# A change to a kernel

A Trainium2 kernel in raw Bass. Each change is traced through the code before it is run; then its result is given, and at the end why.

## The inputs

The reference program's inputs, by name, type and shape:

~~~text
x: float32 [6250, 256]
src: int32 [200000]
dst: int32 [200000]
L0_gnn_Wk: float32 [256, 256]
L0_gnn_bk: float32 [256]
L0_gnn_Wq: float32 [256, 256]
L0_gnn_bq: float32 [256]
L0_gnn_Wv: float32 [256, 256]
L0_gnn_bv: float32 [256]
L0_gnn_Wa: float32 [256, 256]
L0_gnn_ba: float32 [256]
L0_gnn_rel_att: float32 [8, 32, 32]
L0_gnn_rel_msg: float32 [8, 32, 32]
L0_gnn_rel_pri: float32 [8]
L0_gnn_skip: float32 []
L0_mix_kln_weight: float32 [8, 1, 32]
L0_mix_kln_bias: float32 [8, 1, 32]
L0_mix_vln_weight: float32 [8, 1, 32]
L0_mix_vln_bias: float32 [8, 1, 32]
L0_ffn_Wg: float32 [256, 8]
L0_ffn_bg: float32 [8]
L0_ffn_W1: float32 [8, 256, 1024]
L0_ffn_b1: float32 [8, 1024]
L0_ffn_W2: float32 [8, 1024, 256]
L0_ffn_b2: float32 [8, 256]
~~~

## The kernel

This version passes the check below. Parts that the changes do not touch are left out, as marked.

~~~python
from contextlib import ExitStack
import concourse.bass as bass
from concourse import mybir
F32 = mybir.dt.float32
I32 = mybir.dt.int32
U32 = mybir.dt.uint32
ALU = mybir.AluOpType
ACT = mybir.ActivationFunctionType
X = mybir.AxisListType.X
P = 128
N = 6250
E = 200000
D = 256
H = 8
DK = D // H
HALVES = D // P
NT = 50
RT = -(-N // P)
NP = NT * P
SLOTS = 8
GROUPS = 8
FAST = SLOTS * GROUPS
UNROLL = 3
BLOCKS = 13
EROWS = BLOCKS * P
SCHED = 512
SKIP = 65536.0
PASSES = -(-RT * GROUPS // UNROLL)
NEG = -1.0e30
LN_EPS = 1e-5
NE = 8
HID = 1024
HC = HID // P
TOK = 2 * P
PJ = 9
ATT = 30
SPL = 12
FFN = 12
def bcast(ap, dims):
    return ap.to_broadcast(dims)
def build(nc, a, out):
    kvd = nc.dram_tensor("kv_table", (NP, 2 * D), F32, kind="Internal").ap()
    xntd = nc.dram_tensor("xn_transposed", (NT, P, D), F32, kind="Internal").ap()
    aggd = nc.dram_tensor("aggregated", (NT, P, D), F32, kind="Internal").ap()
    rpd = nc.dram_tensor("row_pointers", ((NT + 1) * P, 1), I32, kind="Internal").ap()
    schedd = nc.dram_tensor("schedule", (SCHED, 1), I32, kind="Internal").ap()
    with ExitStack() as root:
        root.enter_context(nc.allow_non_contiguous_dma(reason="columns of a few thousand entries, once"))
        def sb(ctx, name, shape, dt=F32):
            return ctx.enter_context(nc.sbuf_tensor(name, shape, dt))
        def pb(ctx, name, shape, dt=F32):
            return ctx.enter_context(nc.psum_tensor(name, shape, dt))
        def sem(name):
            return root.enter_context(nc.semaphore(name))
        ident = sb(root, "ident", [P, P])
        ones = sb(root, "ones", [P, P])
        a_fold = sb(root, "a_fold", [P, HALVES, D])
        mix_w = sb(root, "mix_w", [P, HALVES, P])
        aba = sb(root, "aba", [P, D])
# ... lines 60 to 77 left out
        bias = sb(pro, "bias", [P, 3 * D])
# ... lines 79 to 175 left out
        w1 = sb(root, "w1", [P, NE, HALVES, HID])
        w2 = sb(root, "w2", [P, NE, HC, D])
        wg = sb(root, "wg", [P, HALVES, NE])
        b1 = sb(root, "b1", [P, NE * HC])
        b1r = sb(root, "b1r", [NE * HC, P])
        b2 = sb(root, "b2", [NE, D])
        bgb = sb(root, "bgb", [P, NE])
        iotae = sb(root, "iotae", [P, NE])
        fx = sb(root, "fx", [P, 2, D])
        fxnt = sb(root, "fxnt", [P, 2, HALVES, P])
        fagg = sb(root, "fagg", [P, 2, D])
        faggt = sb(root, "faggt", [P, 2, HALVES, P])
        x2 = sb(root, "x2", [P, 2, D])
        x3 = sb(root, "x3", [P, 2, D])
        x3t = sb(root, "x3t", [P, HALVES, TOK])
        fst = sb(root, "fst", [P, 2, 6])
        fmv = sb(root, "fmv", [P, 2, 2])
        frs = sb(root, "frs", [P, 2, 1])
        lg = sb(root, "lg", [P, 2, NE])
        top = sb(root, "top", [P, 2, 8])
        topi = sb(root, "topi", [P, 2, 8], U32)
        topf = sb(root, "topf", [P, 2, 8])
        gw = sb(root, "gw", [P, 2, 4])
        wd = sb(root, "wd", [P, 2, NE])
        wd2 = sb(root, "wd2", [P, 2, NE])
        wdt = sb(root, "wdt", [NE, 2, P])
        hid = sb(root, "hid", [P, 2, HC, TOK])
        ffn_ps = ExitStack()
        ps_h = pb(ffn_ps, "ps_h", [P, 4, 2, TOK])
        ps_y = pb(ffn_ps, "ps_y", [P, 2, 2, D])
        ps_a = pb(ffn_ps, "ps_a", [P, 2, D])
        ps_b = pb(ffn_ps, "ps_b", [P, 512])
        names = """pool_const w_in small_in first_in dve_pre dve_prj dve_att dve_pjl dve_attl dve_spt dve_spl dve_ffl ffn_step dve_step act_pre pe_pre
# ... lines 209 to 213 left out
            w_ffn w_ffns fx_in fagg_in fxn_in agt_ps agt_sb res_ps var2 std2 x3_ready x3_ps x3_sb gate_ps gate_d gate_e gate_n wd_ready wdt_ps wdt_sb
            b2_ps h_ps h_sb y_ps y_used out_ready outd in_free b1_ps ffn_const""".split()
        S = {n: sem(n) for n in names}
# ... lines 217 to 220 left out
        def chain(eng, s, i=0, per=0, first=0):
            n = [0]
            def link(ins, carry=False):
                n[0] += 1
                ins.then_inc(s, 1)
                eng.wait_ge(s, i * per + first + n[0])
                if carry:
                    eng.sem_inc(S["dve_step"], 1)
            link.n = n
            return link
# ... lines 231 to 233 left out
        def gather(pool, dst_ap, table, idx_ap, bound, s):
            pool.indirect_dma_start(out=dst_ap, out_offset=None, in_=table,
                                    in_offset=bass.IndirectOffsetOnAxis(ap=idx_ap, axis=0),
                                    bounds_check=bound, oob_is_err=False).then_inc(s, 16)
        def pool_wait(pool, s, value):
            pool.wait_ge(s, value)
            pool.sem_inc(S["pool_step"], 1)
        @block.sync
        def _(sp):
# ... lines 243 to 279 left out
            sp.sem_inc(S["agg_ready"], 1)
            sp.dma_start(wg[:, :, :], a["L0_ffn_Wg"].rearrange("(c p) n -> p c n", p=P)).then_inc(S["w_ffns"], 16)
            sp.dma_start(b1r[:, :], a["L0_ffn_b1"].rearrange("e (c p) -> (e c) p", p=P)).then_inc(S["w_ffns"], 16)
            sp.dma_start(b2[:, :], a["L0_ffn_b2"]).then_inc(S["w_ffns"], 16)
            sp.dma_start(bgb[:, :], a["L0_ffn_bg"].partition_broadcast(P)).then_inc(S["w_ffns"], 16)
            for e in range(NE):
                sp.dma_start(w1[:, e], a["L0_ffn_W1"][e].rearrange("(c p) n -> p c n", p=P)).then_inc(S["w_ffn"], 16)
                sp.dma_start(w2[:, e], a["L0_ffn_W2"][e].rearrange("(c p) n -> p c n", p=P)).then_inc(S["w_ffn"], 16)
            sp.sem_inc(S["x2_free"], 1)
            def load(i):
                sp.dma_start(fagg[:, :, :], aggd[bass.ds(2 * i, 2)].rearrange("t p f -> p t f")).then_inc(S["fx_in"], 16)
                sp.dma_start(fxnt[:, :, :, :], xntd[bass.ds(2 * i, 2)].rearrange("t p (c f) -> p t c f", c=HALVES))\
                    .then_inc(S["fx_in"], 16)
                sp.dma_start(fx[:, :, :], a["x"][bass.ds(2 * i * P, TOK), :].rearrange("(t p) f -> p t f", p=P))\
                    .then_inc(S["fx_in"], 16)
            def store(i):
                sp.wait_ge(S["out_ready"], i + 1)
                sp.dma_start(out[bass.ds(2 * i * P, TOK), :].rearrange("(t p) f -> p t f", p=P), x2[:, :, :])\
                    .then_inc(S["outd"], 16)
                sp.wait_ge(S["outd"], 16 * i + 16)
                sp.sem_inc(S["x2_free"], 1)
            load(0)
            with sp.Fori(0, NT // 2 - 1) as i:
                sp.wait_ge(S["in_free"], i + 1)
                load(i + 1)
                store(i)
            store(NT // 2 - 1)
            sp.wait_ge(S["outd"], 16 * (NT // 2))
        @block.gpsimd
        def _(pool):
            g = nc.gpsimd
            g.memset(ident[:, :], 0.0).then_inc(S["pool_const"], 1)
            g.memset(ones[:, :], 1.0).then_inc(S["pool_const"], 1)
            g.memset(rel[:, :, :, :], 0.0).then_inc(S["pool_const"], 1)
# ... lines 314 to 375 left out
            g.iota(topi[:, 0, :], [[1, NE]], base=0, channel_multiplier=0).then_inc(S["ffn_const"], 1)
        @block.tensor
        def _(pe):
# ... lines 379 to 409 left out
            nc.tensor.transpose(ps_small[0:NT, 0:P], deg_f[:, :], ident[:, :]).then_inc(S["pe_pre"], 1)
# ... lines 411 to 467 left out
            pe.wait_ge(S["agg_ready"], 1)
            pe.wait_ge(S["w_ffns"], 64)
            nc.tensor.transpose(ps_b[:, 0:NE * HC], b1r[:, :], ident[0:NE * HC, 0:NE * HC]).then_inc(S["b1_ps"], 1)
            pe.wait_ge(S["w_ffn"], 16 * 2 * NE)
            pe.wait_ge(S["ffn_const"], 2)
            with pe.Fori(0, NT // 2) as i:
                pe.wait_ge(S["fx_in"], 48 * i + 48)
                pe.wait_ge(S["ffn_step"], i + 1)
                for b in range(2):
                    for c in range(HALVES):
                        ins = nc.tensor.transpose(ps_a[:, b, c * P:(c + 1) * P], fagg[:, b, c * P:(c + 1) * P], ident[:, :])
                ins.then_inc(S["agt_ps"], 1)
                pe.wait_ge(S["agt_sb"], i + 1)
                for b in range(2):
                    for c in range(HALVES):
                        mm(ps_a[:, b, :], faggt[:, b, c, :], a_fold[:, c, :], start=(c == 0), stop=False, skip_group_check=True)
                    for c in range(HALVES):
                        ins = mm(ps_a[:, b, c * P:(c + 1) * P], fxnt[:, b, c, :], mix_w[:, c, :], start=False,
                                 stop=(c == 1), skip_group_check=True)
                ins.then_inc(S["res_ps"], 1)
                pe.wait_ge(S["x3_ready"], i + 1)
                for b in range(2):
                    for c in range(HALVES):
                        ins = nc.tensor.transpose(ps_a[:, c, b * P:(b + 1) * P], x3[:, b, c * P:(c + 1) * P], ident[:, :])
                ins.then_inc(S["x3_ps"], 1)
                pe.wait_ge(S["x3_sb"], i + 1)
                for b in range(2):
                    for c in range(HALVES):
                        ins = mm(ps_b[:, 64 + b * NE:64 + (b + 1) * NE], x3t[:, c, b * P:(b + 1) * P], wg[:, c, :],
                                 start=(c == 0), stop=(c == HALVES - 1), skip_group_check=True)
                ins.then_inc(S["gate_ps"], 1)
                def up(e):
                    for q in range(HC // 2):
                        pe.wait_ge(S["h_sb"], 32 * i + 4 * e + q + 1)
                        for j in range(2):
                            c0 = (2 * q + j) * P
                            for c in range(HALVES):
                                ins = mm(ps_h[:, q, j, :], w1[:, e, c, c0:c0 + P], x3t[:, c, :],
                                         start=(c == 0), stop=(c == HALVES - 1), skip_group_check=True)
                        ins.then_inc(S["h_ps"], 1)
                def down(e):
                    pe.wait_ge(S["h_sb"], 32 * i + 4 * (e + 1) + 4)
                    pe.wait_ge(S["y_used"], 8 * i + e + 1)
                    for b in range(2):
                        for c in range(HC):
                            ins = mm(ps_y[:, e % 2, b, :], hid[:, e % 2, c, b * P:(b + 1) * P], w2[:, e, c, :],
                                     start=(c == 0), stop=(c == HC - 1))
                    ins.then_inc(S["y_ps"], 1)
                up(0)
                for e in range(1, NE):
                    up(e)
                    down(e - 1)
                down(NE - 1)
                pe.wait_ge(S["wd_ready"], i + 1)
                for b in range(2):
                    ins = nc.tensor.transpose(ps_b[0:NE, 128 + b * P:128 + (b + 1) * P], wd[:, b, :], ident[:, :])
                ins.then_inc(S["wdt_ps"], 1)
                pe.wait_ge(S["wdt_sb"], i + 1)
                for b in range(2):
                    ins = mm(ps_a[:, b, :], wdt[:, b, :], b2[:, :], start=True, stop=True)
                ins.then_inc(S["b2_ps"], 1)
        @block.scalar
        def _(act):
# ... lines 531 to 573 left out
            act.wait_ge(S["agg_ready"], 1)
            act.wait_ge(S["b1_ps"], 1)
            ac(b1[:, :], ps_b[:, 0:NE * HC], ACT.Copy).then_inc(S["ffn_const"], 1)
            act.wait_ge(S["ffn_const"], 2)
            act.sem_inc(S["h_sb"], 4)
            with act.Fori(0, NT // 2) as i:
                act.wait_ge(S["agt_ps"], i + 1)
                ac(faggt[:, :, :, :], ps_a[:, :, :].rearrange("p b (c f) -> p b c f", c=HALVES), ACT.Copy).then_inc(S["agt_sb"], 1)
                act.wait_ge(S["var2"], i + 1)
                ac(frs[:, :, :], fmv[:, :, 1:2], ACT.Sqrt, bias=eps_ln).then_inc(S["std2"], 1)
                act.wait_ge(S["x3_ps"], i + 1)
                ac(x3t[:, :, :], ps_a[:, :, :], ACT.Copy).then_inc(S["x3_sb"], 1)
                act.wait_ge(S["gate_d"], i + 1)
                ac(gw[:, :, 1:2], gw[:, :, 0:1], ACT.Exp).then_inc(S["gate_e"], 1)
                for e in range(NE):
                    for q in range(HC // 2):
                        act.wait_ge(S["h_ps"], 32 * i + 4 * e + q + 1)
                        if e > 1:
                            act.wait_ge(S["y_ps"], 8 * i + e - 1)
                        for j in range(2):
                            c = 2 * q + j
                            ins = ac(hid[:, e % 2, c, :], ps_h[:, q, j, :], ACT.Gelu, bias=b1[:, e * HC + c:e * HC + c + 1])
                        ins.then_inc(S["h_sb"], 1)
                act.wait_ge(S["wdt_ps"], i + 1)
                ac(wdt[:, :, :], ps_b[0:NE, 128:128 + 2 * P].rearrange("p (b f) -> p b f", b=2), ACT.Copy).then_inc(S["wdt_sb"], 1)
        @block.vector
        def _(dve):
# ... lines 601 to 625 left out
            v.tensor_copy(a_fold[:, :, :], ps_small[:, :].rearrange("p (c n) -> p c n", c=HALVES)).then_inc(S["dve_pre"], 1)
# ... lines 627 to 754 left out
            def column(tab, t, w):
                return tab[:, bass.ds(t, 1), :].rearrange("p a f -> p (a f)")
            def e3(k):
                return ex[k][:, :].rearrange("p (s h) -> p s h", s=SLOTS)
            def heads(ap):
                return ap.rearrange("p (h d) -> p h d", h=H)
# ... lines 761 to 763 left out
            def scores(k):
                return red(ex[k][:, :], prod[:, :].rearrange("p (a d) -> p a d", d=DK), X, ALU.add)
            def mask(k, neg):
                return tt(e3(k), e3(k), bcast(neg.unsqueeze(2), [P, SLOTS, H]), ALU.add)
            def minus_max(k):
                return red(hneg[k][:, :], e3(k).rearrange("p s h -> p h s"), X, ALU.max, negate=True)
            def running(k, t):
                return tt(nmax[k][:, :], hneg[k][:, :], column(m_tab, t, H), ALU.min)
# ... lines 772 to 791 left out
            def tile_of(place):
                return place // GROUPS
# ... lines 794 to 895 left out
            dve.wait_ge(S["ffn_const"], 2)
            dve.wait_ge(S["w_ffns"], 64)
            link(v.tensor_copy(iotae[:, :], topi[:, 0, :]))
            dve.sem_inc(S["y_used"], 2)
            dve.sem_inc(S["ffn_step"], 1)
            with dve.Fori(0, NT // 2) as i:
                ln = chain(dve, S["dve_ffl"], i, FFN)
                dve.wait_ge(S["res_ps"], i + 1)
                dve.wait_ge(S["fx_in"], 48 * i + 48)
                dve.wait_ge(S["x2_free"], i + 1)
                ln(tt(x2[:, :, :], ps_a[:, :, :], fx[:, :, :], ALU.add))
                dve.sem_inc(S["in_free"], 1)
                ln(tt(x2[:, :, :], x2[:, :, :], bcast(aba[:, :].unsqueeze(1), [P, 2, D]), ALU.add))
                for b in pairs:
                    ins = v.bn_stats(fst[:, b, :], x2[:, b, :])
                ln(ins, carry=True)
                v.bn_aggr(fmv[:, 0, :], fst[:, 0, :])
                v.bn_aggr(fmv[:, 1, :], fst[:, 1, :]).then_inc(S["var2"], 1)
                dve.wait_ge(S["std2"], i + 1)
                ln(v.reciprocal(frs[:, :, :], frs[:, :, :]))
                for b in pairs:
                    ins = ts(x3[:, b, :], x2[:, b, :], fmv[:, b, 0:1], frs[:, b, :], ALU.subtract, ALU.mult)
                ins.then_inc(S["x3_ready"], 1)
                dve.wait_ge(S["gate_ps"], i + 1)
                ln(tt(lg[:, :, :], ps_b[:, 64:64 + 2 * NE].rearrange("p (b e) -> p b e", b=2),
                      bcast(bgb[:, :].unsqueeze(1), [P, 2, NE]), ALU.add), carry=True)
                for b in pairs:
                    ins = v.max(top[:, b, :], lg[:, b, :])
                ln(ins, carry=True)
                for b in pairs:
                    v.max_index(topi[:, b, :], top[:, b, :], lg[:, b, :])
                tt(gw[:, :, 0:1], top[:, :, 1:2], top[:, :, 0:1], ALU.subtract).then_inc(S["gate_d"], 1)
                dve.wait_ge(S["gate_d"], i + 1)
                ln(v.tensor_copy(topf[:, :, :], topi[:, :, :]))
                dve.wait_ge(S["gate_e"], i + 1)
                ln(ts(gw[:, :, 2:3], gw[:, :, 1:2], 1.0, None, ALU.add))
                ln(v.reciprocal(gw[:, :, 3:4], gw[:, :, 2:3]))
                ln(tt(gw[:, :, 2:3], gw[:, :, 1:2], gw[:, :, 3:4], ALU.mult))
                for b in pairs:
                    ts(wd[:, b, :], iotae[:, :], topf[:, b, 0:1], gw[:, b, 3:4], ALU.is_equal, ALU.mult)
                    ins = ts(wd2[:, b, :], iotae[:, :], topf[:, b, 1:2], gw[:, b, 2:3], ALU.is_equal, ALU.mult)
                ln(ins)
                tt(wd[:, :, :], wd[:, :, :], wd2[:, :, :], ALU.add).then_inc(S["wd_ready"], 1)
                dve.wait_ge(S["wd_ready"], i + 1)
                for e in range(NE):
                    dve.wait_ge(S["y_ps"], 8 * i + e + 1)
                    for b in pairs:
                        ins = stt(x2[:, b, :], ps_y[:, e % 2, b, :], wd[:, b, e:e + 1], x2[:, b, :], ALU.mult, ALU.add)
                    ins.then_inc(S["y_used"], 1)
                    dve.wait_ge(S["y_used"], 8 * i + e + 3)
                dve.wait_ge(S["b2_ps"], i + 1)
                ln(tt(x2[:, :, :], x2[:, :, :], ps_a[:, :, :], ALU.add))
                dve.sem_inc(S["out_ready"], 1)
                dve.sem_inc(S["ffn_step"], 1)
                assert ln.n[0] == FFN, ln.n[0]
def kernel(**inputs):
    import numpy as np
    import concourse.bacc as bacc
    from concourse.bass_utils import run_bass_kernel_spmd as run
    nc = bacc.Bacc("TRN2", target_bir_lowering=False, num_devices=1)
    arrays = {k: np.ascontiguousarray(v) for k, v in inputs.items()}
    arrays["x"] = np.concatenate([arrays["x"], np.zeros((NP - N, D), arrays["x"].dtype)])
    arrays["src"] = np.concatenate([arrays["src"], np.zeros(FAST, arrays["src"].dtype)]).reshape(-1, 1)
    arrays["dst"] = np.concatenate([arrays["dst"], np.full(EROWS * P - E, 1 << 20, arrays["dst"].dtype)]).reshape(EROWS, P)
    for k in arrays:
        if "ln_" in k:
            arrays[k] = arrays[k].reshape(-1)
    arrays["L0_gnn_skip"] = arrays["L0_gnn_skip"].reshape(1)
    dram = {k: nc.dram_tensor(k, v.shape, mybir.dt.from_np(v.dtype), kind="ExternalInput").ap() for k, v in arrays.items()}
    out = nc.dram_tensor("out", (NP, D), F32, kind="ExternalOutput").ap()
    build(nc, dram, out)
    r = run(nc, [arrays], core_ids=[0])
    return r.results[0]["out"][:N]
~~~

## The check

Each version is built for the chip and then run in the instruction-level simulator with its race detector on. The run must end, and the outputs must be finite and agree with the reference within bounds. A version can fail by a data race, a semaphore race, a deadlock, NaN or inf, wrong values, a read of memory that it has not written, or a refusal by the build. The simulator fills memory that was never written with NaN and refuses most reads of bytes that still belong to an earlier tile.

## Change 1, to the kernel above

~~~diff
--- before.py
+++ after.py
@@ -32,10 +32,15 @@
 HID = 1024
 HC = HID // P
 TOK = 2 * P
+NB = 5
+CAP = NP
+LEAST = -(-2 * NP // TOK)
+MOST = LEAST + NE
+TABLE = 64
 PJ = 9
 ATT = 30
 SPL = 12
-FFN = 12
+RTL = 18
 def bcast(ap, dims):
     return ap.to_broadcast(dims)
 def build(nc, a, out):
@@ -43,6 +48,9 @@
     xntd = nc.dram_tensor("xn_transposed", (NT, P, D), F32, kind="Internal").ap()
     aggd = nc.dram_tensor("aggregated", (NT, P, D), F32, kind="Internal").ap()
     rpd = nc.dram_tensor("row_pointers", ((NT + 1) * P, 1), I32, kind="Internal").ap()
+    x2d = nc.dram_tensor("residual", (NP, D), F32, kind="Internal").ap()
+    xsd = nc.dram_tensor("routed_rows", (NE * CAP + TOK, D), F32, kind="Internal").ap()
+    ysd = nc.dram_tensor("expert_rows", (MOST * TOK, D), F32, kind="Internal").ap()
     schedd = nc.dram_tensor("schedule", (SCHED, 1), I32, kind="Internal").ap()
     with ExitStack() as root:
         root.enter_context(nc.allow_non_contiguous_dma(reason="columns of a few thousand entries, once"))
@@ -178,41 +186,73 @@
         wg = sb(root, "wg", [P, HALVES, NE])
         b1 = sb(root, "b1", [P, NE * HC])
         b1r = sb(root, "b1r", [NE * HC, P])
-        b2 = sb(root, "b2", [NE, D])
+        b2b = sb(root, "b2b", [P, NE, D])
         bgb = sb(root, "bgb", [P, NE])
+        iota_i = sb(root, "iota_i", [P, NE], I32)
         iotae = sb(root, "iotae", [P, NE])
-        fx = sb(root, "fx", [P, 2, D])
-        fxnt = sb(root, "fxnt", [P, 2, HALVES, P])
-        fagg = sb(root, "fagg", [P, 2, D])
-        faggt = sb(root, "faggt", [P, 2, HALVES, P])
-        x2 = sb(root, "x2", [P, 2, D])
-        x3 = sb(root, "x3", [P, 2, D])
-        x3t = sb(root, "x3t", [P, HALVES, TOK])
-        fst = sb(root, "fst", [P, 2, 6])
-        fmv = sb(root, "fmv", [P, 2, 2])
-        frs = sb(root, "frs", [P, 2, 1])
-        lg = sb(root, "lg", [P, 2, NE])
-        top = sb(root, "top", [P, 2, 8])
-        topi = sb(root, "topi", [P, 2, 8], U32)
-        topf = sb(root, "topf", [P, 2, 8])
-        gw = sb(root, "gw", [P, 2, 4])
-        wd = sb(root, "wd", [P, 2, NE])
-        wd2 = sb(root, "wd2", [P, 2, NE])
-        wdt = sb(root, "wdt", [NE, 2, P])
-        hid = sb(root, "hid", [P, 2, HC, TOK])
-        ffn_ps = ExitStack()
-        ps_h = pb(ffn_ps, "ps_h", [P, 4, 2, TOK])
-        ps_y = pb(ffn_ps, "ps_y", [P, 2, 2, D])
-        ps_a = pb(ffn_ps, "ps_a", [P, 2, D])
-        ps_b = pb(ffn_ps, "ps_b", [P, 512])
-        names = """pool_const w_in small_in first_in dve_pre dve_prj dve_att dve_pjl dve_attl dve_spt dve_spl dve_ffl ffn_step dve_step act_pre pe_pre
+        region = sb(root, "region", [P, NE])
+        below = sb(root, "below", [P, P])
+        zrows = sb(root, "zrows", [P, 2, D])
+        route_w = sb(root, "route_w", [P, NT, 2])
+        rows_y = sb(root, "rows_y", [P, NT * 2])
+        route_r = sb(root, "route_r", [P, NT, 2], I32)
+        base = sb(root, "base", [P, NE])
+        route_f = sb(root, "route_f", [P, 2, NT * 2])
+        tf = sb(root, "tf", [P, 5, NE])
+        ti = sb(root, "ti", [P, 4, NE], I32)
+        fpos_ei = sb(root, "fpos_ei", [1, TABLE], I32)
+        frow = sb(root, "frow", [1, 3, TABLE])
+        trow = sb(root, "trow", [1, TABLE], I32)
+        rt = ExitStack()
+        fx = sb(rt, "fx", [P, NB, D])
+        fxnt = sb(rt, "fxnt", [P, NB, HALVES, P])
+        fagg = sb(rt, "fagg", [P, NB, D])
+        faggt = sb(rt, "faggt", [P, NB, HALVES, P])
+        x2 = sb(rt, "x2", [P, NB, D])
+        x3 = sb(rt, "x3", [P, NB, D])
+        x3t = sb(rt, "x3t", [P, NB, HALVES, P])
+        fst = sb(rt, "fst", [P, NB, 6])
+        fmv = sb(rt, "fmv", [P, NB, 2])
+        frs = sb(rt, "frs", [P, NB, 1])
+        lg = sb(rt, "lg", [P, NB, NE])
+        top = sb(rt, "top", [P, NB, 8])
+        topi = sb(rt, "topi", [P, NB, 8], U32)
+        topf = sb(rt, "topf", [P, NB, 8])
+        gw = sb(rt, "gw", [P, NB, 4])
+        pick = sb(rt, "pick", [P, 2, NB, NE])
+        both = sb(rt, "both", [P, NB, NE])
+        posn = sb(rt, "posn", [P, NB, NE])
+        prow = sb(rt, "prow", [P, 2, NB, NE])
+        rowf = sb(rt, "rowf", [P, 2, NB])
+        rowi = sb(rt, "rowi", [P, 2, NB], I32)
+        rt_ps = ExitStack()
+        ps_r = pb(rt_ps, "ps_r", [P, NB + 1, D])
+        ps_t2 = pb(rt_ps, "ps_t2", [P, NB + 1, D])
+        ps_b = pb(rt_ps, "ps_b", [P, 512])
+        rt_ps.close()
+        rt.close()
+        xp = ExitStack()
+        xs = sb(xp, "xs", [P, 2, D])
+        xst = sb(xp, "xst", [P, HALVES, TOK])
+        hid = sb(xp, "hid", [P, HC, TOK])
+        yst = sb(xp, "yst", [P, 2, D])
+        xp_ps = ExitStack()
+        ps_h = pb(xp_ps, "ps_h", [P, 4, 2, TOK])
+        ps_y = pb(xp_ps, "ps_y", [P, 2, 512])
+        ps_x = pb(xp_ps, "ps_x", [P, 2, D])
+        xp_ps.close()
+        xp.close()
+        cidx = [sb(root, f"cidx{b}", [P, 2], I32) for b in range(2)]
+        cy = [sb(root, f"cy{b}", [P, 2, D]) for b in range(2)]
+        cx = [sb(root, f"cx{b}", [P, D]) for b in range(2)]
+        names = """pool_const w_in small_in first_in dve_pre dve_prj dve_att dve_pjl dve_attl dve_spt dve_spl dve_rtl dve_cbl c_free0 c_free1 cx_in0 cx_in1 cy_in0 cy_in1 cr0 cr1 out0 out1 dve_step act_pre pe_pre
             block_ready rows_in start_ready start_out end_in window_in sched_ready sched_out sched_in prep_done
             tables_ready pool_step pool_ready
             xnt_ready kvst_ready st_free xnt_out kv_out x2_free x_in0 x_in1 x_free var_ready std_ready xn_ready xt_ps hss_ready hstd_ready
             nh_ready proj_ps gram_ps x_loaded prj_stored gram_done mix_ready
             va_ready vb_ready half_summed summed o_idx o_winin o_kvidx o_gath o_sready o_pready o_vready o_sum att_done agg_out agg_ready left
-            w_ffn w_ffns fx_in fagg_in fxn_in agt_ps agt_sb res_ps var2 std2 x3_ready x3_ps x3_sb gate_ps gate_d gate_e gate_n wd_ready wdt_ps wdt_sb
-            b2_ps h_ps h_sb y_ps y_used out_ready outd in_free b1_ps ffn_const""".split()
+            w_ffn w_ffns fx_in in_free agt_ps agt_sb res_ps var2 std2 x3_ready x3_ps x3_sb gate_ps gate_d gate_e both_ready rank_ps rows_ready scattered x2_ready x2_out route_done scat_free
+            tab_ready dve_tab zero_out xs_in xs_free xs_ps xs_sb h_ps h_sb hid_done y_ps y_used y_ready y_out y_free experts_done cx_in cidx_ready cy_in out_ready outd b1_ps b1_sb ffn_const""".split()
         S = {n: sem(n) for n in names}
         idx_ready = [sem(f"idx_ready{k}") for k in range(UNROLL)]
         gathered = [sem(f"gathered{k}") for k in range(UNROLL)]
@@ -280,31 +320,63 @@
             sp.sem_inc(S["agg_ready"], 1)
             sp.dma_start(wg[:, :, :], a["L0_ffn_Wg"].rearrange("(c p) n -> p c n", p=P)).then_inc(S["w_ffns"], 16)
             sp.dma_start(b1r[:, :], a["L0_ffn_b1"].rearrange("e (c p) -> (e c) p", p=P)).then_inc(S["w_ffns"], 16)
-            sp.dma_start(b2[:, :], a["L0_ffn_b2"]).then_inc(S["w_ffns"], 16)
             sp.dma_start(bgb[:, :], a["L0_ffn_bg"].partition_broadcast(P)).then_inc(S["w_ffns"], 16)
+            sp.dma_start(b2b[:, :, :], a["L0_ffn_b2"].partition_broadcast(P)).then_inc(S["w_ffns"], 16)
+            def load(i):
+                sp.dma_start(fagg[:, :, :], aggd[bass.ds(NB * i, NB)].rearrange("t p f -> p t f")).then_inc(S["fx_in"], 16)
+                sp.dma_start(fxnt[:, :, :, :], xntd[bass.ds(NB * i, NB)].rearrange("t p (c f) -> p t c f", c=HALVES))\
+                    .then_inc(S["fx_in"], 16)
+                sp.dma_start(fx[:, :, :], a["x"][bass.ds(NB * P * i, NB * P), :].rearrange("(t p) f -> p t f", p=P))\
+                    .then_inc(S["fx_in"], 16)
+            def store(i):
+                sp.wait_ge(S["x2_ready"], i + 1)
+                sp.dma_start(x2d[bass.ds(NB * P * i, NB * P), :].rearrange("(t p) f -> p t f", p=P), x2[:, :, :])\
+                    .then_inc(S["x2_out"], 16)
+                sp.wait_ge(S["x2_out"], 16 * i + 16)
+                sp.sem_inc(S["x2_free"], 1)
+            sp.sem_inc(S["x2_free"], 1)
+            load(0)
             for e in range(NE):
                 sp.dma_start(w1[:, e], a["L0_ffn_W1"][e].rearrange("(c p) n -> p c n", p=P)).then_inc(S["w_ffn"], 16)
                 sp.dma_start(w2[:, e], a["L0_ffn_W2"][e].rearrange("(c p) n -> p c n", p=P)).then_inc(S["w_ffn"], 16)
-            sp.sem_inc(S["x2_free"], 1)
-            def load(i):
-                sp.dma_start(fagg[:, :, :], aggd[bass.ds(2 * i, 2)].rearrange("t p f -> p t f")).then_inc(S["fx_in"], 16)
-                sp.dma_start(fxnt[:, :, :, :], xntd[bass.ds(2 * i, 2)].rearrange("t p (c f) -> p t c f", c=HALVES))\
-                    .then_inc(S["fx_in"], 16)
-                sp.dma_start(fx[:, :, :], a["x"][bass.ds(2 * i * P, TOK), :].rearrange("(t p) f -> p t f", p=P))\
-                    .then_inc(S["fx_in"], 16)
-            def store(i):
-                sp.wait_ge(S["out_ready"], i + 1)
-                sp.dma_start(out[bass.ds(2 * i * P, TOK), :].rearrange("(t p) f -> p t f", p=P), x2[:, :, :])\
-                    .then_inc(S["outd"], 16)
-                sp.wait_ge(S["outd"], 16 * i + 16)
-                sp.sem_inc(S["x2_free"], 1)
-            load(0)
-            with sp.Fori(0, NT // 2 - 1) as i:
+            with sp.Fori(0, NT // NB - 1) as i:
                 sp.wait_ge(S["in_free"], i + 1)
                 load(i + 1)
                 store(i)
-            store(NT // 2 - 1)
-            sp.wait_ge(S["outd"], 16 * (NT // 2))
+            store(NT // NB - 1)
+            sp.wait_ge(S["tab_ready"], 1)
+            for e in range(NE):
+                row = sp.value_load(ti[0:1, 2, e:e + 1], min_val=0, max_val=NE * CAP)
+                sp.dma_start(xsd[bass.ds(row, TOK), :].rearrange("(b p) f -> p b f", p=P), zrows[:, :, :])\
+                    .then_inc(S["zero_out"], 16)
+            for t in range(LEAST, MOST):
+                sp.dma_start(ysd[t * TOK:(t + 1) * TOK, :].rearrange("(b p) f -> p b f", p=P), zrows[:, :, :])\
+                    .then_inc(S["zero_out"], 16)
+            sp.wait_ge(S["zero_out"], 16 * (NE + MOST - LEAST))
+            sp.wait_ge(S["route_done"], 3)
+            def tile_row(f):
+                return sp.value_load(trow[0:1, bass.ds(f, 1)], min_val=0, max_val=NE * CAP - TOK)
+            def load_rows(f):
+                sp.wait_ge(S["xs_free"], f + 1)
+                sp.dma_start(xs[:, :, :], xsd[bass.ds(tile_row(f), TOK), :].rearrange("(b p) f -> p b f", p=P))\
+                    .then_inc(S["xs_in"], 16)
+            tiles = sp.value_load(ti[0:1, 3, 0:1], min_val=NE, max_val=MOST)
+            sp.sem_inc(S["y_free"], 1)
+            load_rows(0)
+            with sp.Fori(0, tiles) as f:
+                load_rows(f + 1)
+                sp.wait_ge(S["y_ready"], f + 1)
+                sp.dma_start(ysd[bass.ds(f * TOK, TOK), :].rearrange("(b p) f -> p b f", p=P), yst[:, :, :])\
+                    .then_inc(S["y_out"], 16)
+                sp.wait_ge(S["y_out"], 16 * f + 16)
+                sp.sem_inc(S["y_free"], 1)
+            sp.sem_inc(S["experts_done"], 1)
+            with sp.Fori(0, NT // 2) as i:
+                for b in range(2):
+                    sp.wait_ge(S[f"c_free{b}"], i + 1)
+                    sp.dma_start(cx[b][:, :], x2d[bass.ds((2 * i + b) * P, P), :]).then_inc(S[f"cx_in{b}"], 16)
+            sp.wait_ge(S["out0"], 16 * (NT // 2))
+            sp.wait_ge(S["out1"], 16 * (NT // 2))
         @block.gpsimd
         def _(pool):
             g = nc.gpsimd
@@ -373,7 +445,30 @@
                             gather(pool, kv[0][:, s, :], kvd, idx[0][:, s:s + 1], N - 1, S["o_gath"])
             pool.sem_inc(S["left"], 1)
             pool.wait_ge(S["agg_ready"], 1)
-            g.iota(topi[:, 0, :], [[1, NE]], base=0, channel_multiplier=0).then_inc(S["ffn_const"], 1)
+            g.iota(iota_i[:, :], [[1, NE]], base=0, channel_multiplier=0).then_inc(S["ffn_const"], 1)
+            g.iota(fpos_ei[:, :], [[1, TABLE]], base=0, channel_multiplier=0).then_inc(S["ffn_const"], 1)
+            g.memset(zrows[:, :, :], 0.0).then_inc(S["ffn_const"], 1)
+            g.memset(below[:, :], 1.0).then_inc(S["ffn_const"], 1)
+            pool.wait_ge(S["ffn_const"], 4)
+            g.affine_select(out=below[:, :], in_=below[:, :], compare_op=ALU.is_ge, fill=0.0, base=-1,
+                            pattern=[[1, P]], channel_multiplier=-1).then_inc(S["ffn_const"], 1)
+            pool.sem_inc(S["scat_free"], 1)
+            with pool.Fori(0, NT // NB) as i:
+                pool_wait(pool, S["rows_ready"], i + 1)
+                for b in range(NB):
+                    for j in range(2):
+                        pool.indirect_dma_start(out=xsd, out_offset=bass.IndirectOffsetOnAxis(ap=rowi[:, j, b:b + 1], axis=0),
+                                                in_=x3[:, b, :], in_offset=None, bounds_check=NE * CAP - 1,
+                                                oob_is_err=False).then_inc(S["scattered"], 16)
+                pool_wait(pool, S["scattered"], 32 * NB * i + 32 * NB)
+                pool.sem_inc(S["scat_free"], 1)
+            pool.sem_inc(S["route_done"], 1)
+            pool.wait_ge(S["experts_done"], 1)
+            with pool.Fori(0, NT // 2) as i:
+                for b in range(2):
+                    pool_wait(pool, S["cidx_ready"], 2 * i + b + 1)
+                    for j in range(2):
+                        gather(pool, cy[b][:, j, :], ysd, cidx[b][:, j:j + 1], MOST * TOK - 1, S[f"cy_in{b}"])
         @block.tensor
         def _(pe):
             mm = nc.tensor.matmul
@@ -468,64 +563,70 @@
             pe.wait_ge(S["agg_ready"], 1)
             pe.wait_ge(S["w_ffns"], 64)
             nc.tensor.transpose(ps_b[:, 0:NE * HC], b1r[:, :], ident[0:NE * HC, 0:NE * HC]).then_inc(S["b1_ps"], 1)
-            pe.wait_ge(S["w_ffn"], 16 * 2 * NE)
-            pe.wait_ge(S["ffn_const"], 2)
-            with pe.Fori(0, NT // 2) as i:
+            pe.wait_ge(S["ffn_const"], 5)
+            pe.wait_ge(S["b1_sb"], 1)
+            with pe.Fori(0, NT // NB) as i:
                 pe.wait_ge(S["fx_in"], 48 * i + 48)
-                pe.wait_ge(S["ffn_step"], i + 1)
-                for b in range(2):
+                for b in range(NB):
                     for c in range(HALVES):
-                        ins = nc.tensor.transpose(ps_a[:, b, c * P:(c + 1) * P], fagg[:, b, c * P:(c + 1) * P], ident[:, :])
+                        ins = nc.tensor.transpose(ps_t2[:, b, c * P:(c + 1) * P], fagg[:, b, c * P:(c + 1) * P], ident[:, :])
                 ins.then_inc(S["agt_ps"], 1)
                 pe.wait_ge(S["agt_sb"], i + 1)
-                for b in range(2):
+                for b in range(NB):
                     for c in range(HALVES):
-                        mm(ps_a[:, b, :], faggt[:, b, c, :], a_fold[:, c, :], start=(c == 0), stop=False, skip_group_check=True)
+                        mm(ps_r[:, b, :], faggt[:, b, c, :], a_fold[:, c, :], start=(c == 0), stop=False, skip_group_check=True)
                     for c in range(HALVES):
-                        ins = mm(ps_a[:, b, c * P:(c + 1) * P], fxnt[:, b, c, :], mix_w[:, c, :], start=False,
+                        ins = mm(ps_r[:, b, c * P:(c + 1) * P], fxnt[:, b, c, :], mix_w[:, c, :], start=False,
                                  stop=(c == 1), skip_group_check=True)
                 ins.then_inc(S["res_ps"], 1)
                 pe.wait_ge(S["x3_ready"], i + 1)
-                for b in range(2):
+                for b in range(NB):
                     for c in range(HALVES):
-                        ins = nc.tensor.transpose(ps_a[:, c, b * P:(b + 1) * P], x3[:, b, c * P:(c + 1) * P], ident[:, :])
+                        ins = nc.tensor.transpose(ps_t2[:, b, c * P:(c + 1) * P], x3[:, b, c * P:(c + 1) * P], ident[:, :])
                 ins.then_inc(S["x3_ps"], 1)
                 pe.wait_ge(S["x3_sb"], i + 1)
-                for b in range(2):
+                for b in range(NB):
                     for c in range(HALVES):
-                        ins = mm(ps_b[:, 64 + b * NE:64 + (b + 1) * NE], x3t[:, c, b * P:(b + 1) * P], wg[:, c, :],
+                        ins = mm(ps_b[:, b * NE:(b + 1) * NE], x3t[:, b, c, :], wg[:, c, :],
                                  start=(c == 0), stop=(c == HALVES - 1), skip_group_check=True)
                 ins.then_inc(S["gate_ps"], 1)
-                def up(e):
+                pe.wait_ge(S["both_ready"], i + 1)
+                sel = both[:, :, :].rearrange("p b e -> p (b e)")
+                mm(ps_b[:, 64:64 + NB * NE], below[:, :], sel, start=True, stop=True)
+                mm(ps_b[:, 128:128 + NB * NE], ones[:, :], sel, start=True, stop=True).then_inc(S["rank_ps"], 1)
+            pe.sem_inc(S["route_done"], 1)
+            pe.wait_ge(S["tab_ready"], 1)
+            pe.wait_ge(S["w_ffn"], 16 * 2 * NE)
+            pe.sem_inc(S["xs_free"], 1)
+            def turn(f):
+                pe.wait_ge(S["xs_in"], 16 * f + 16)
+                for b in range(2):
+                    for c in range(HALVES):
+                        ins = nc.tensor.transpose(ps_x[:, c, b * P:(b + 1) * P], xs[:, b, c * P:(c + 1) * P], ident[:, :])
+                ins.then_inc(S["xs_ps"], 1)
+            turn(0)
+            for e in range(NE):
+                n = pe.value_load(ti[0:1, 0, e:e + 1], min_val=1, max_val=CAP // TOK)
+                n0 = pe.value_load(ti[0:1, 1, e:e + 1], min_val=0, max_val=TABLE - 1)
+                with pe.Fori(0, n) as i:
+                    f = n0 + i
+                    pe.wait_ge(S["xs_sb"], f + 1)
                     for q in range(HC // 2):
-                        pe.wait_ge(S["h_sb"], 32 * i + 4 * e + q + 1)
+                        pe.wait_ge(S["h_sb"], 4 * f + q + 1)
                         for j in range(2):
                             c0 = (2 * q + j) * P
                             for c in range(HALVES):
-                                ins = mm(ps_h[:, q, j, :], w1[:, e, c, c0:c0 + P], x3t[:, c, :],
+                                ins = mm(ps_h[:, q, j, :], w1[:, e, c, c0:c0 + P], xst[:, c, :],
                                          start=(c == 0), stop=(c == HALVES - 1), skip_group_check=True)
                         ins.then_inc(S["h_ps"], 1)
-                def down(e):
-                    pe.wait_ge(S["h_sb"], 32 * i + 4 * (e + 1) + 4)
-                    pe.wait_ge(S["y_used"], 8 * i + e + 1)
+                    turn(f + 1)
+                    pe.wait_ge(S["h_sb"], 4 * f + 8)
                     for b in range(2):
+                        pe.wait_ge(S["y_used"], 2 * f + b + 1)
                         for c in range(HC):
-                            ins = mm(ps_y[:, e % 2, b, :], hid[:, e % 2, c, b * P:(b + 1) * P], w2[:, e, c, :],
+                            ins = mm(ps_y[:, b, 0:D], hid[:, c, b * P:(b + 1) * P], w2[:, e, c, :],
                                      start=(c == 0), stop=(c == HC - 1))
-                    ins.then_inc(S["y_ps"], 1)
-                up(0)
-                for e in range(1, NE):
-                    up(e)
-                    down(e - 1)
-                down(NE - 1)
-                pe.wait_ge(S["wd_ready"], i + 1)
-                for b in range(2):
-                    ins = nc.tensor.transpose(ps_b[0:NE, 128 + b * P:128 + (b + 1) * P], wd[:, b, :], ident[:, :])
-                ins.then_inc(S["wdt_ps"], 1)
-                pe.wait_ge(S["wdt_sb"], i + 1)
-                for b in range(2):
-                    ins = mm(ps_a[:, b, :], wdt[:, b, :], b2[:, :], start=True, stop=True)
-                ins.then_inc(S["b2_ps"], 1)
+                        ins.then_inc(S["y_ps"], 1)
         @block.scalar
         def _(act):
             ac = nc.scalar.activation
@@ -573,29 +674,46 @@
             act.sem_inc(S["left"], 1)
             act.wait_ge(S["agg_ready"], 1)
             act.wait_ge(S["b1_ps"], 1)
-            ac(b1[:, :], ps_b[:, 0:NE * HC], ACT.Copy).then_inc(S["ffn_const"], 1)
-            act.wait_ge(S["ffn_const"], 2)
-            act.sem_inc(S["h_sb"], 4)
-            with act.Fori(0, NT // 2) as i:
+            ac(b1[:, :], ps_b[:, 0:NE * HC], ACT.Copy).then_inc(S["b1_sb"], 1)
+            with act.Fori(0, NT // NB) as i:
                 act.wait_ge(S["agt_ps"], i + 1)
-                ac(faggt[:, :, :, :], ps_a[:, :, :].rearrange("p b (c f) -> p b c f", c=HALVES), ACT.Copy).then_inc(S["agt_sb"], 1)
+                ac(faggt[:, :, :, :], ps_t2[:, 0:NB, :].rearrange("p b (c f) -> p b c f", c=HALVES), ACT.Copy)\
+                    .then_inc(S["agt_sb"], 1)
                 act.wait_ge(S["var2"], i + 1)
                 ac(frs[:, :, :], fmv[:, :, 1:2], ACT.Sqrt, bias=eps_ln).then_inc(S["std2"], 1)
                 act.wait_ge(S["x3_ps"], i + 1)
-                ac(x3t[:, :, :], ps_a[:, :, :], ACT.Copy).then_inc(S["x3_sb"], 1)
+                ac(x3t[:, :, :, :], ps_t2[:, 0:NB, :].rearrange("p b (c f) -> p b c f", c=HALVES), ACT.Copy)\
+                    .then_inc(S["x3_sb"], 1)
                 act.wait_ge(S["gate_d"], i + 1)
                 ac(gw[:, :, 1:2], gw[:, :, 0:1], ACT.Exp).then_inc(S["gate_e"], 1)
-                for e in range(NE):
+            act.wait_ge(S["tab_ready"], 1)
+            act.wait_ge(S["route_done"], 3)
+            act.sem_inc(S["h_sb"], 4)
+            def turned(f):
+                act.wait_ge(S["xs_ps"], f + 1)
+                ac(xst[:, :, :], ps_x[:, :, :], ACT.Copy).then_inc(S["xs_sb"], 1)
+            turned(0)
+            act.sem_inc(S["xs_free"], 1)
+            for e in range(NE):
+                n = act.value_load(ti[0:1, 0, e:e + 1], min_val=1, max_val=CAP // TOK)
+                n0 = act.value_load(ti[0:1, 1, e:e + 1], min_val=0, max_val=TABLE - 1)
+                with act.Fori(0, n) as i:
+                    f = n0 + i
                     for q in range(HC // 2):
-                        act.wait_ge(S["h_ps"], 32 * i + 4 * e + q + 1)
-                        if e > 1:
-                            act.wait_ge(S["y_ps"], 8 * i + e - 1)
+                        act.wait_ge(S["h_ps"], 4 * f + q + 1)
                         for j in range(2):
                             c = 2 * q + j
-                            ins = ac(hid[:, e % 2, c, :], ps_h[:, q, j, :], ACT.Gelu, bias=b1[:, e * HC + c:e * HC + c + 1])
+                            ins = ac(hid[:, c, :], ps_h[:, q, j, :], ACT.Gelu, bias=b1[:, e * HC + c:e * HC + c + 1])
                         ins.then_inc(S["h_sb"], 1)
-                act.wait_ge(S["wdt_ps"], i + 1)
-                ac(wdt[:, :, :], ps_b[0:NE, 128:128 + 2 * P].rearrange("p (b f) -> p b f", b=2), ACT.Copy).then_inc(S["wdt_sb"], 1)
+                    turned(f + 1)
+                    act.sem_inc(S["xs_free"], 1)
+            with act.Fori(0, NT // 2) as i:
+                for b in range(2):
+                    act.wait_ge(S[f"cr{b}"], i + 1)
+                    act.dma_start(out[bass.ds((2 * i + b) * P, P), :], cx[b][:, :]).then_inc(S[f"out{b}"], 16)
+                for b in range(2):
+                    act.wait_ge(S[f"out{b}"], 16 * i + 16)
+                    act.sem_inc(S[f"c_free{b}"], 1)
         @block.vector
         def _(dve):
             v = nc.vector
@@ -893,61 +1011,135 @@
             link(tt(acc4, acc4, bcast(z_tab[:, :, :].rearrange("p t h -> p (t h)").unsqueeze(2), [P, NT * H, DK]), ALU.mult))
             dve.sem_inc(S["att_done"], 1)
             dve.wait_ge(S["agg_ready"], 1)
-            dve.wait_ge(S["ffn_const"], 2)
+            dve.wait_ge(S["ffn_const"], 5)
             dve.wait_ge(S["w_ffns"], 64)
-            link(v.tensor_copy(iotae[:, :], topi[:, 0, :]))
-            dve.sem_inc(S["y_used"], 2)
-            dve.sem_inc(S["ffn_step"], 1)
-            with dve.Fori(0, NT // 2) as i:
-                ln = chain(dve, S["dve_ffl"], i, FFN)
+            link(v.tensor_copy(iotae[:, :], iota_i[:, :]))
+            link(ts(region[:, :], iotae[:, :], float(CAP), None, ALU.mult))
+            link(v.memset(base[:, :], 0.0))
+            tiles_b = range(NB)
+            with dve.Fori(0, NT // NB) as i:
+                ln = chain(dve, S["dve_rtl"], i, RTL)
                 dve.wait_ge(S["res_ps"], i + 1)
                 dve.wait_ge(S["fx_in"], 48 * i + 48)
                 dve.wait_ge(S["x2_free"], i + 1)
-                ln(tt(x2[:, :, :], ps_a[:, :, :], fx[:, :, :], ALU.add))
+                ln(tt(x2[:, :, :], ps_r[:, 0:NB, :], fx[:, :, :], ALU.add))
                 dve.sem_inc(S["in_free"], 1)
-                ln(tt(x2[:, :, :], x2[:, :, :], bcast(aba[:, :].unsqueeze(1), [P, 2, D]), ALU.add))
-                for b in pairs:
+                ln(tt(x2[:, :, :], x2[:, :, :], bcast(aba[:, :].unsqueeze(1), [P, NB, D]), ALU.add))
+                dve.sem_inc(S["x2_ready"], 1)
+                for b in tiles_b:
                     ins = v.bn_stats(fst[:, b, :], x2[:, b, :])
                 ln(ins, carry=True)
-                v.bn_aggr(fmv[:, 0, :], fst[:, 0, :])
-                v.bn_aggr(fmv[:, 1, :], fst[:, 1, :]).then_inc(S["var2"], 1)
+                for b in tiles_b:
+                    ins = v.bn_aggr(fmv[:, b, :], fst[:, b, :])
+                ins.then_inc(S["var2"], 1)
                 dve.wait_ge(S["std2"], i + 1)
                 ln(v.reciprocal(frs[:, :, :], frs[:, :, :]))
-                for b in pairs:
+                dve.wait_ge(S["scat_free"], i + 1)
+                for b in tiles_b:
                     ins = ts(x3[:, b, :], x2[:, b, :], fmv[:, b, 0:1], frs[:, b, :], ALU.subtract, ALU.mult)
                 ins.then_inc(S["x3_ready"], 1)
                 dve.wait_ge(S["gate_ps"], i + 1)
-                ln(tt(lg[:, :, :], ps_b[:, 64:64 + 2 * NE].rearrange("p (b e) -> p b e", b=2),
-                      bcast(bgb[:, :].unsqueeze(1), [P, 2, NE]), ALU.add), carry=True)
-                for b in pairs:
+                ln(tt(lg[:, :, :], ps_b[:, 0:NB * NE].rearrange("p (b e) -> p b e", b=NB),
+                      bcast(bgb[:, :].unsqueeze(1), [P, NB, NE]), ALU.add), carry=True)
+                for b in tiles_b:
                     ins = v.max(top[:, b, :], lg[:, b, :])
                 ln(ins, carry=True)
-                for b in pairs:
-                    v.max_index(topi[:, b, :], top[:, b, :], lg[:, b, :])
+                for b in tiles_b:
+                    ins = v.max_index(topi[:, b, :], top[:, b, :], lg[:, b, :])
                 tt(gw[:, :, 0:1], top[:, :, 1:2], top[:, :, 0:1], ALU.subtract).then_inc(S["gate_d"], 1)
                 dve.wait_ge(S["gate_d"], i + 1)
                 ln(v.tensor_copy(topf[:, :, :], topi[:, :, :]))
+                for j in range(2):
+                    ins = tt(pick[:, j], bcast(iotae[:, :].unsqueeze(1), [P, NB, NE]),
+                             bcast(topf[:, :, j:j + 1], [P, NB, NE]), ALU.is_equal)
+                ln(ins)
+                tt(both[:, :, :], pick[:, 0], pick[:, 1], ALU.add).then_inc(S["both_ready"], 1)
                 dve.wait_ge(S["gate_e"], i + 1)
                 ln(ts(gw[:, :, 2:3], gw[:, :, 1:2], 1.0, None, ALU.add))
                 ln(v.reciprocal(gw[:, :, 3:4], gw[:, :, 2:3]))
-                ln(tt(gw[:, :, 2:3], gw[:, :, 1:2], gw[:, :, 3:4], ALU.mult))
+                v.tensor_copy(route_w[:, bass.ds(NB * i, NB), 0:1], gw[:, :, 3:4])
+                tt(route_w[:, bass.ds(NB * i, NB), 1:2], gw[:, :, 1:2], gw[:, :, 3:4], ALU.mult)
+                dve.wait_ge(S["rank_ps"], i + 1)
+                for b in tiles_b:
+                    tt(posn[:, b, :], ps_b[:, 64 + b * NE:64 + (b + 1) * NE], base[:, :], ALU.add)
+                    ln(tt(base[:, :], ps_b[:, 128 + b * NE:128 + (b + 1) * NE], base[:, :], ALU.add))
+                ln(tt(posn[:, :, :], posn[:, :, :], bcast(region[:, :].unsqueeze(1), [P, NB, NE]), ALU.add))
+                for j in range(2):
+                    ins = tt(prow[:, j], pick[:, j], posn[:, :, :], ALU.mult)
+                ln(ins)
+                ln(red(rowf[:, :, :], prow[:, :, :, :], X, ALU.add))
+                v.tensor_copy(route_f[:, 0, bass.ds(2 * NB * i, 2 * NB)].rearrange("p (t j) -> p j t", j=2), rowf[:, :, :])
+                v.tensor_copy(rowi[:, :, :], rowf[:, :, :]).then_inc(S["rows_ready"], 1)
+                assert ln.n[0] == RTL, ln.n[0]
+            cnt, tn, tend, gain, zr = (tf[:, j, :] for j in range(5))
+            dve.wait_ge(S["rows_ready"], NT // NB)
+            link(ts(cnt, base[:, :], float(TOK - 1), None, ALU.add))
+            link(v.tensor_copy(ti[:, 0, :], cnt))
+            link(ts(ti[:, 1, :], ti[:, 0, :], TOK.bit_length() - 1, None, ALU.logical_shift_right))
+            link(v.tensor_copy(tn, ti[:, 1, :]))
+            link(ts(tn, tn, 1.0, None, ALU.max))
+            link(v.tensor_tensor_scan(tend, ones[:, 0:NE], tn, 0.0, ALU.mult, ALU.add))
+            link(ts(gain, tn, -float(TOK), float(CAP), ALU.mult, ALU.add))
+            link(tt(zr, region[:, :], base[:, :], ALU.add))
+            v.tensor_copy(ti[:, 0, :], tn)
+            v.tensor_copy(ti[:, 2, :], zr)
+            v.tensor_copy(ti[:, 3, 0:1], tend[:, NE - 1:NE])
+            link(tt(ti[:, 1, :], tend, tn, ALU.subtract))
+            pos_f, row_f, add_f = (frow[0:1, j, :] for j in range(3))
+            link(v.tensor_copy(pos_f, fpos_ei[:, :]))
+            link(ts(row_f, pos_f, float(TOK), None, ALU.mult))
+            for e in range(NE - 1):
+                link(ts(add_f, pos_f, tend[0:1, e:e + 1], gain[0:1, e:e + 1], ALU.is_ge, ALU.mult))
+                link(tt(row_f, row_f, add_f, ALU.add))
+            link(ts(add_f, pos_f, tend[0:1, NE - 1:NE], None, ALU.is_lt))
+            link(tt(row_f, row_f, add_f, ALU.mult))
+            link(v.tensor_copy(trow[:, :], row_f))
+            dve.sem_inc(S["route_done"], 1)
+            dve.sem_inc(S["tab_ready"], 1)
+            for e in range(NE - 1):
+                link(ts(route_f[:, 1, :], route_f[:, 0, :], float(CAP * (e + 1)), gain[:, e:e + 1], ALU.is_ge, ALU.mult))
+                if e == 0:
+                    link(tt(rows_y[:, :], route_f[:, 0, :], route_f[:, 1, :], ALU.subtract))
+                else:
+                    link(tt(rows_y[:, :], rows_y[:, :], route_f[:, 1, :], ALU.subtract))
+            link(v.tensor_copy(route_r[:, :, :].rearrange("p t j -> p (t j)"), rows_y[:, :]))
+            dve.sem_inc(S["y_used"], 2)
+            dve.wait_ge(S["route_done"], 3)
+            for e in range(NE):
+                n = dve.value_load(ti[0:1, 0, e:e + 1], min_val=1, max_val=CAP // TOK)
+                n0 = dve.value_load(ti[0:1, 1, e:e + 1], min_val=0, max_val=TABLE - 1)
+                with dve.Fori(0, n) as i:
+                    f = n0 + i
+                    dve.wait_ge(S["y_free"], f + 1)
+                    for b in pairs:
+                        dve.wait_ge(S["y_ps"], 2 * f + b + 1)
+                        tt(yst[:, b, :], ps_y[:, b, 0:D], b2b[:, e, :], ALU.add).then_inc(S["y_used"], 1)
+                    dve.wait_ge(S["y_used"], 2 * f + 4)
+                    dve.sem_inc(S["y_ready"], 1)
+            dve.wait_ge(S["experts_done"], 1)
+            dve.sem_inc(S["c_free0"], 1)
+            dve.sem_inc(S["c_free1"], 1)
+            def combine(b, i):
+                dve.wait_ge(S[f"cy_in{b}"], 32 * i + 32)
+                dve.wait_ge(S[f"cx_in{b}"], 16 * i + 16)
+                for j in range(2):
+                    w = route_w[:, bass.ds(2 * i + b, 1), j:j + 1].rearrange("p a j -> p (a j)")
+                    stt(cx[b][:, :], cy[b][:, j, :], w, cx[b][:, :], ALU.mult, ALU.add)\
+                        .then_inc(S["dve_cbl" if j == 0 else f"cr{b}"], 1)
+                    if j == 0:
+                        dve.wait_ge(S["dve_cbl"], 2 * i + b + 1)
+                dve.wait_ge(S[f"cr{b}"], i + 1)
+            def next_rows(b, t):
+                v.tensor_copy(cidx[b][:, :], route_r[:, bass.ds(t, 1), :].rearrange("p a j -> p (a j)"))\
+                    .then_inc(S["cidx_ready"], 1)
+            next_rows(0, 0)
+            next_rows(1, 1)
+            with dve.Fori(0, NT // 2 - 1) as i:
                 for b in pairs:
-                    ts(wd[:, b, :], iotae[:, :], topf[:, b, 0:1], gw[:, b, 3:4], ALU.is_equal, ALU.mult)
-                    ins = ts(wd2[:, b, :], iotae[:, :], topf[:, b, 1:2], gw[:, b, 2:3], ALU.is_equal, ALU.mult)
-                ln(ins)
-                tt(wd[:, :, :], wd[:, :, :], wd2[:, :, :], ALU.add).then_inc(S["wd_ready"], 1)
-                dve.wait_ge(S["wd_ready"], i + 1)
-                for e in range(NE):
-                    dve.wait_ge(S["y_ps"], 8 * i + e + 1)
-                    for b in pairs:
-                        ins = stt(x2[:, b, :], ps_y[:, e % 2, b, :], wd[:, b, e:e + 1], x2[:, b, :], ALU.mult, ALU.add)
-                    ins.then_inc(S["y_used"], 1)
-                    dve.wait_ge(S["y_used"], 8 * i + e + 3)
-                dve.wait_ge(S["b2_ps"], i + 1)
-                ln(tt(x2[:, :, :], x2[:, :, :], ps_a[:, :, :], ALU.add))
-                dve.sem_inc(S["out_ready"], 1)
-                dve.sem_inc(S["ffn_step"], 1)
-                assert ln.n[0] == FFN, ln.n[0]
+                    combine(b, i)
+                    next_rows(b, 2 * i + 2 + b)
+            for b in pairs:
+                combine(b, NT // 2 - 1)
 def kernel(**inputs):
     import numpy as np
     import concourse.bacc as bacc
~~~

### Trace

1. Diff in order.
 - Constants: NB=5, CAP=6400, LEAST=50, MOST=58, TABLE=64, RTL=18.
 - DRAM `x2d`, `xsd` (51456 rows), `ysd` (14848 rows).
 - SBUF: root routing tables, `rt` buffers, then `xp` buffers, then `cidx`, `cy`, `cx` in root. PSUM: `ps_r`, `ps_t2`, `ps_b`, then `ps_h`, `ps_y`, `ps_x`.
 - Semaphore names.
 - sync: loads of five tiles, x2 store, zero rows, expert tile loads and stores, combine loads.
 - gpsimd: constants, scatters, combine gathers.
 - tensor: routing loop, then expert loops with run-time counts.
 - scalar: the same two phases, then output DMAs.
 - vector: routing, tables, expert bias, combine.

2. PSUM space. `ps_r` is 6·256·4 = 6144 bytes, three banks; `ps_t2` three, `ps_b` one: seven. The second set is 4 + 2 + 1 = seven. Each 256-column output stays inside one bank, and accumulation groups in a bank run one after another, so a later `start` clears only finished groups. The Trainium skill's PSUM page gives that clear as whole bank by quadrant, harmless here.

3. RTL. The `ln` calls are: two x2 adds, bn_stats, reciprocal, lg, max, topf, pick, add, reciprocal (10), five `base` adds (15), region, prow, red: 18. The assert holds.

4. Routing semaphores, trip 0. `load(0)` gives fx_in 48. PE transposes, `agt_sb` 1, then `res_ps` 1. DVE adds, `in_free` 1, and sync issues `load(1)`; PE has finished with `fagg` and `fxnt` by res_ps. `x2_free` starts at 1, store(0) makes it 2, and trip 1 needs 2. Trip 9 needs 10, and store(8) supplies it. `scat_free` starts at 1 and protects both `x3` and `rowi`, since the wait stands before both writes. Ten scatters of 16 make 160 = 32·NB. These counts agree.

5. `ps_b` between gate, rank and DVE. Rank matmuls wait `both_ready`, after DVE linked its read of the logits. The next gate waits `x3_ready`, after DVE linked the last `base` add. No bank conflict remains. The b1 read is closed by `pe.wait_ge(S["b1_sb"], 1)`.

6. Values. `affine_select` keeps j - p - 1 >= 0, a strict prefix, so `posn` is a rank. `base` + 255 shifted right by 8, and at least 1, is the tile count; `gain` = 6400 - 256·tn; `row_f` becomes e·6400 + 256·(pos - earlier tiles). `rows_y` subtracts the same gains. Position `tiles` is masked to row 0. With at most 58 tiles, index 58 is inside 64. Values stay below 2^24, exact in fp32.

7. Are all rows of `xsd` that are read written? A tile set ends at most 255 rows past the count, and the zero DMA writes 256 rows from the count. It covers an empty expert too. Sync issues it after `tab_ready`, before the last scatters need have landed. By row numbers they are disjoint unless one expert holds over 6144 of the 6400 rows; a detector that takes the whole `xsd` as a scatter's footprint would object, but that is behaviour of the detector not shown.

8. SBUF reuse from `rt` to `xp`. `xs`, `xst`, `hid`, `yst` take freed bytes. Sync, scalar and vector wait `route_done` 3, from pool after scatters, PE after its loop, DVE after the tables. PE's first access waits `xs_in`, behind the same wait. Ordered.

9. Expert loop, f = 0, with one tile per trip. `h_sb` starts at 4, so up-matmuls wait 1..4. Act gelus bring 8; PE waits `4 * f + 8` = 8. `y_used` starts at 2; PE waits 1 and 2; at f = 1 it waits 3 and 4, after DVE's reads. `xs_free`: PE 1, act after `turned(0)` 2, and `load_rows(1)` waits 2. `hid` is rewritten only after the next `h_ps`, behind the earlier down-matmuls, as the Trainium skill's TensorE page states matmuls complete in order. No cycle appears.

10. Last trip, f = T - 1. Sync runs `load_rows(T)`, a prefetch no one computes on. PE runs `turn(T)` before its down-matmuls, incrementing `xs_ps`. Act, after its gelus, runs `turned(T)`:
 `ac(xst[:, :, :], ps_x[:, :, :], ACT.Copy).then_inc(S["xs_sb"], 1)`, which writes `xst` once more. Who waits for that write? PE waits `xs_sb` f + 1 = T in this trip, but the copy produces T + 1, and no later expert trip exists. The following `xs_free` increment is also unwaited: `load_rows(T)` needed T + 1, which came from `turned(T - 1)`.

11. Does it matter where `xst` lies? `xp.close()` precedes `cidx`, `cy`, `cx`, so these can take the bytes `xp` gave back, as `xp` takes those of `rt`. With that placement, from the common base: `xs` 0 to 2048, `xst` 2048 to 4096. The two `cidx` take a few bytes each, `cy0` 2048, `cy1` the next 2048, about 2 KiB to 4 KiB plus padding. `cy1`, and the end of `cy0`, lie on `xst`.

12. Is the first gather ordered behind the copy by another path? The gather into `cy1` waits `cidx_ready` 2, from DVE after `experts_done`. Sync increments that after `y_out` of tile T - 1, which follows `y_ready`, which follows DVE's adds, which follow PE's last down-matmuls, which wait `h_sb` 4T + 4. That is satisfied by the last gelus, which stand before `turned(T)` on act. So the chain carries act only up to the gelus. Act's next wait, `cr0`, comes from DVE and orders act after others, not others after act. `c_free0` for the first trip comes from DVE. Hence a write of `xst` by ScalarE and a DMA write of `cy1` in the same bytes have no order. In time the copy is likely to finish early, yet nothing states it.

13. The remaining `xp` buffers do close: `xs` was filled and read before PE's last down-matmul; `hid` was read by it; `yst` was drained by `y_out`.

14. Combine counts. `cy_in` 32 per trip and buffer, `cx_in` 16, `dve_cbl` 2i + b + 1, `cidx_ready` in the order 1, 2, 3; output DMA waits `cr` and `c_free` follows `out`. No count disagrees.

15. Space: weights take 128 KiB, `rt` about 36 KiB, the other printed root buffers about 25 KiB; left-out root buffers prevent a total.

16. Weighing. The unordered pair of steps 10 to 12 exists on every schedule, provided that the freed bytes are reused as in step 11. The zero-row overlap of step 7 points to the same letter but is weaker. Deadlock, wrong values and PSUM conflicts found no support. The forecast is a data race on the last `xst` copy against the `cy` gather.

Verdict before the run: it fails with a data race (chance of passing: 25 in 100).

### Result

The version failed with a data race.

~~~text
RaceCondition: Single-core race (core 0)
WRITE(cy0) without proper synchronization with prior op WRITE(xst) which is Activation instruction #3802, but this WRITE is only synchronized with Activation instructions through #3801. The current op is SDMA packets on SWDGE queue 0 (qPoolDynamic) engines 0,1,2,3,4,5,6,7,8,9,10,11,12,13,14,15 (#2797 on engine 0).
Prior Instruction I-2914 : ACT Activation wait:S[xs_ps]>=R[Activation_tmp_2911] out=[dt.float32@xst_set:[[512, 128], [1, 512]]] in=[dt.float32@ps_x_set:[[512, 128], [1, 512]], 0, 1, 0] func=ActivationFunctionType.Copy  update:S[xs_sb]++1
Current Instruction I-1090 :  PL DMACopy out=[dt.float32@cy0_set+256:[[512, 128], [1, 256]]] in=[dt.float32@expert_rows_set:[[256, 14848], [1, 256]], dt.int32@cidx0_set+1:[[2, 128], [1, 1]], R[Pool_val_14847_1088]] queue=qPoolDynamic mode=Copy oob_is_err=False cce_op=AluOpType.bypass single_packet=False ant_dge_precooked=False  update:S[cy_in0]+=16
~~~

## Trying a fix

Steps 10 to 12 found this. The unordered prior write, Activation #3802 (I-2914), is the last `turned(T)` copy into `xst`; I-1090 gathers `cidx0` column 1 into `cy0` from element 256, the end placed on `xst`. Order reaches only #3801.

~~~diff
--- before.py
+++ after.py
@@ -371,4 +371,5 @@
                 sp.wait_ge(S["y_out"], 16 * f + 16)
                 sp.sem_inc(S["y_free"], 1)
+            sp.wait_ge(S["xs_free"], tiles + 2)
             sp.sem_inc(S["experts_done"], 1)
             with sp.Fori(0, NT // 2) as i:
@@ -707,4 +708,5 @@
                         ins.then_inc(S["h_sb"], 1)
                     turned(f + 1)
+                    act.wait_ge(S["xs_sb"], f + 2)
                     act.sem_inc(S["xs_free"], 1)
             with act.Fori(0, NT // 2) as i:
~~~

Scalar now sees each copy complete before raising `xs_free`. That count ends at 1 + 1 + T = T + 2, and sync waits for it before `experts_done`, which gates vector and, through it, every combine write. The copy needs only the already issued `load_rows(T)` and `turn(T)`, so no cycle appears. No space is added. The remaining risk is a fault later in the combine phase that this race hid, or wrong values; its printed counts agree. Chance of passing: 84 in 100.

The patched version passed the check.

The run confirms the cure: the last copy is ordered before the combine writes. It was not run on a chip. "Scalar now sees each copy complete before raising `xs_free`" is false for `turned(0)`, whose raise follows without a wait on `xs_sb`. Only the last trip needs the new scalar wait; on earlier trips it also orders the next `xs` load after the copy, which nothing requires. Neither hunk was tested alone.

## Why change 1 failed

The deciding rule, from the message: a write into reused bytes must be ordered after the previous owner's last write. Before the change the printed FFN buffers in SBUF, `x3t` among them, were all held in `root`, so no later buffer took their bytes. On a chip the engines are independent, as the Trainium skill's page "Trainium Architecture — The Big Picture" says, so the order is truly missing; but the copy probably ends well before the result DMA and the gather, so visible harm is unclear (not run).

The trace in hindsight. The forecast was right, and steps 10 to 12 decided it. Step 12 followed the gather into `cy1`; the reported one is the second gather into `cy0`, the end that step 11 had placed on `xst`.

Step 7 has a small false count: "at most 255 rows past the count". An empty expert still gets one tile, so it is 256 rows; the 256 zero rows still cover it.

Step 11 rested on assumed placement, which the message supports. Step 7's doubt about scatters beside zero DMAs is settled for the checker in this run: the patched version keeps those lines and passes. Step 15 left the space total open; the failing version already got through the build and into the run, and the patched version allocates the same buffers.

To carry over. When a change frees a phase's buffers and allocates later ones in the same bytes, check that every read and write of the old buffers is ordered before each write, from any engine or queue, to a new buffer that takes the same bytes. The last prefetch iteration's unused writes are easy to miss, since no consumer waits on them.
